# Patch embedding, quantised gated MLP and top-8 mixture of 32 experts

A Trainium2 kernel in raw Bass, and a series of changes to it. Each change is traced through the code, then its result is given.

The kernel handles 448 tokens as four groups of 112. It embeds and normalises them, runs a quantised gated MLP, and then routes each token to 8 of 32 experts. Each expert is a `Tile` of up to 128 rows: for every tile but `Tile(0)` the pool engine gathers rows of `rows_dram` into eight slots of `got`, the tensor engine multiplies them by weights held in twelve `slots`, and scatters add the weighted results into two DRAM sums. Tokens beyond an expert's first 128 are handled in lists of 32, four lists to a `Quad`, in a loop whose trip count is found at run time. Every engine has its own instruction stream, and named semaphores alone order the streams; at the end both sums and `h` are added into `result` and stored.

## The inputs

The reference program's inputs, by name, type and shape:

~~~text
x: float32 [64, 125, 64]
L0_tok_W: float32 [1024, 512]
L0_tok_b: float32 [512]
L0_tok_g1: float32 [1024]
L0_tok_b1: float32 [1024]
L0_tok_g2: float32 [512]
L0_tok_b2: float32 [512]
L0_attn_w_gate: float32 [2816, 512]
L0_attn_g_gate: float32 [512]
L0_attn_w_down: float32 [512, 1408]
L0_attn_g_down: float32 [1408]
L0_ffn_router_w: float32 [32, 512]
L0_ffn_w_gate: float32 [32, 512, 192]
L0_ffn_w_up: float32 [32, 512, 192]
L0_ffn_w_down: float32 [32, 192, 512]
~~~

## The kernel

This version passes the check below. Parts that the changes do not touch are left out, as marked.

~~~python
import concourse.bass as bass
from concourse import mybir
from contextlib import ExitStack
F32 = mybir.dt.float32
F32R = mybir.dt.float32r
BF16 = mybir.dt.bfloat16
F16 = mybir.dt.float16
I32 = mybir.dt.int32
ALU = mybir.AluOpType
ACT = mybir.ActivationFunctionType
AX = mybir.AxisListType
NB, NPATCH, TIN, FEAT = 64, 7, 16, 64
TOK = NB * NPATCH
NG, G = 4, TOK // 4
KIN = TIN * FEAT
KC = KIN // 128
D = 512
DC = D // 128
I1 = 1408
IC = I1 // 128
NE, TOPK, IE = 32, 8, 192
P = 128
LIST = 32
LEAD = 4
FAR = 6
NL = 96
ROW = D + NE
ROWS = P + TOK
IB = IE - P
WG = 2 * 4 * IE
WCOLS = WG + 2 * D
MAGIC = 1.5 * 2.0 ** 23
QUANT_MAGIC = MAGIC + 0x3E00
R = 12
NLIST = 8
EPS6, EPS5 = 1e-6, 1e-5
UNPICKED = 1024.0
N_ROOTS = 6 * NG
def sought_early(t):
    return Tile(2 * t + 3) if t in (1, 2) else None
def sought_in(t):
    n = 2 * t + LEAD if t < FAR - LEAD else t + FAR
    return Tile(n) if n < NE else Quad(0, n - NE) if n < NE + 2 else None
def wait(eng, sem, value):
    if isinstance(value, int) and value <= 0:
        return
    eng.wait_ge(sem, value)
class Tile:
    def __init__(self, t):
        self.t, self.slot, self.two, self.four, self.eight = t, t % R, t % 2, t % 4, t % 8
    def upto(self, d=0):
        return self.t + d + 1
    def loaded(self):
        return 16 * (self.t // R + 1)
    def gathered(self):
        return 16 * (self.t // 8 + (1 if self.eight else 0))
    def added(self):
        return 16 * (self.t // 2 + 1)
class Quad:
    def __init__(self, k, i):
        self.k, self.i, self.two, self.eight = k, i, i, i
    def upto(self, d=0):
        return 2 * self.k + (NE + self.i + d + 1)
    def first_list(self):
        return NLIST * self.k + 4 * self.i
    def lists(self, u):
        return R * self.k + (NE + 4 * self.i + u + 1)
    def slot_of(self, u):
        return (NE + 4 * self.i + u) % R
    def loaded(self, u):
        return 16 * self.k + 16 * ((NE + 4 * self.i + u) // R + 1)
    def rest_loaded(self):
        return 16 * self.k + 16
    def gathered(self):
        return 16 * self.k + 16 * (NE // 8 + self.i)
# ... lines 76 to 80 left out
def program(nc, x, w_tok, vecs, gb1, w_in, w_down, g_down, w_router, ffn, out):
    rows_dram = nc.dram_tensor("token_rows", (ROWS, ROW), F32).ap()
    acc_dram = [nc.dram_tensor(f"sum{n}", (ROWS, D), F32).ap() for n in range(2)]
    ctx = ExitStack()
    with ctx:
        def sb(name, shape, dt):
            return ctx.enter_context(nc.sbuf_tensor(name, shape, dt))
        def sem(name):
            return ctx.enter_context(nc.semaphore(name))
# ... lines 90 to 93 left out
        def early(cols):
            at[0] += cols
            assert at[0] <= 12 * D
            return scrap[:, at[0] - cols:at[0]]
# ... lines 98 to 114 left out
        def after(cols):
            spare[0] += cols
            assert spare[0] <= DC * I1
            return w_t32[:, spare[0] - cols:spare[0]]
# ... lines 119 to 214 left out
        ps = ctx.enter_context(nc.psum_tensor("ps", [128, 8, 512], F32))
        def bank(b, n=1):
            return ps[:, b:b + n, :].rearrange("p b c -> p (b c)")
        def q2t_parts(g):
            b, first = (6, 9) if g < 3 else (0, 6)
            return ((0, first), bank(b)), ((first, IC), bank(b + 1))
        def q1t_part(g):
            return ps[:, (4, 4, 7, 6)[g], 0:DC * G // 2]
        HALF = I1 // 2
        POOL_COLS = 5 * 128
        def gained(g):
            return 2 * g + 2 if g < NG - 1 else 2 * NG - 1
        def z_bank(g):
            return bank(7 if g < 3 else 2)[0:G, :]
        def low_half(t):
            return t.bitcast(F16)[:, 0::2]
        def got_at(s):
            return (s + 4) % 8
        def patch_bank(g, c):
            b = (0, 6)[g % 2]
            return ps[:, b + c // 4, (c % 4) * G:(c % 4 + 1) * G]
        def gate_up_of(n):
            return slots[n][:, 0:WG].rearrange("p (n c i) -> p n c i", n=2, c=4)
        def rest_rows(n):
            return slice(n % 2 * IB, (n % 2 + 1) * IB)
        def down_of(n):
            return slots[n][:, WG:WG + D]
        def down_rest_of(n):
            return slots[n][rest_rows(n), WG + D:WCOLS]
        def pair_rest_of(n):
            return slots[n - n % 2][rest_rows(n), WG + D:WCOLS]
# ... lines 246 to 317 left out
        sum_ready = sem("sum_ready")
        count_ready = sem("count_ready")
        place_ready = sem("place_ready")
        over_ready = sem("over_ready")
        start_done = sem("start_done")
        owner_ready = sem("owner_ready")
        tables_done = sem("tables_done")
        table_ready = sem("table_ready")
        table_read = sem("table_read")
        pick_ready = sem("pick_ready")
        owns_ready = sem("owns_ready")
        weight_ready = sem("weight_ready")
        where_ready = sem("where_ready")
        spread_done = sem("spread_done")
        y_last = sem("y_last")
        both_ready = sem("both_ready")
        fin_pool = sem("fin_pool")
        h_ready = sem("h_ready")
        place_done = sem("place_done")
        hit_ready = sem("hit_ready")
        idx_ready = sem("idx_ready")
        add_ready = sem("add_ready")
        gu_done = sem("gu_done")
        xt_done = sem("xt_done")
        xt_ready = sem("xt_ready")
        silu_ready = sem("silu_ready")
        hid_ready = sem("hid_ready")
        ht_done = sem("ht_done")
        ht_ready = sem("ht_ready")
        y_done = sem("y_done")
        y_ready = sem("y_ready")
        fin_ready = sem("fin_ready")
        out_done = sem("out_done")
        block = ctx.enter_context(nc.Block())
        ABS_COLS = (slice(0, 8), slice(8, 8 + DC))
        ABS_PART = [0, 3, 6, 9, 11, 14, 17, 20, 22]
        WIN_PART = [0, 6, 11, 17, 22]
        DOWN_PART = [0, 3, 6, 9, 11]
# ... lines 356 to 359 left out
        rows_v = rows_dram[0:TOK, :].rearrange("(p g) r -> p g r", g=NG)
        acc_v = [acc[0:TOK, :].rearrange("(p g) d -> p g d", g=NG) for acc in acc_dram]
        def bcast(v, n):
            return v.rearrange("(a n) -> a n", a=1).broadcast_to([G, n])
        @block.sync
        def _(sp):
            def load_x(g):
                sp.dma_start(xt[:, g, :], x_v[:, g, :]).then_inc(ld_x[g], 16)
            def load_down_piece(m):
                a, b = DOWN_PART[m], DOWN_PART[m + 1]
                sp.dma_start(w_down_raw[:, a:b, :], wdown_v[:, a:b, :]).then_inc(ld_wdown[m], 16)
# ... lines 371 to 377 left out
            def load_in_piece(n):
                a, b = WIN_PART[n], WIN_PART[n + 1]
                sp.dma_start(w_in_raw[:, a:b, :], win_v[:, a:b, :]).then_inc(ld_win[n], 16)
# ... lines 381 to 393 left out
            def load_expert(t):
                n, cols = t % R, WCOLS if t % 2 == 0 else WG + D
                sp.dma_start(slots[n][:, 0:cols], ffn[t, :, 0:cols]).then_inc(ld_gu[n], 16)
            def load_picked(e, n):
                sp.dma_start(slots[n][:, 0:WG + D], ffn[e, :, 0:WG + D]).then_inc(ld_gu[n], 16)
                sp.dma_start(down_rest_of(n), ffn[e, 0:IB, WG + D:WCOLS]).then_inc(ld_rest[n], 16)
# ... lines 400 to 419 left out
            sp.wait_ge(gate_ready, NG)
            sp.dma_start(rows_v[:, :, D:ROW], rows[:, :, D:ROW]).then_inc(rows_out, 16)
            sp.wait_ge(xt_done, 1)
            load_expert(11)
            for t in range(R, NE):
                sp.wait_ge(y_done, t - R + (1 if t % 2 else 2))
                load_expert(t)
            for k, n_pairs in pairs_of(sp, pairs_i, table_ready):
                for n in range(NLIST):
                    s = (NE + n) % R
                    e = sp.value_load(owner_row[0:1, bass.ds(NLIST * k + n, 1)], min_val=0, max_val=NE - 1)
                    sp.wait_ge(y_done, R * k + (NE - R + n + 1))
                    load_picked(bass.ds(e, 1), s)
            for n in range(2):
                sp.wait_ge(added[n], 16 * (NE // 2))
            for g in range(NG):
                for n in range(2):
                    sp.dma_start(part[n][:, g, :], acc_v[n][:, g, :]).then_inc(ld_part[n][g], 16)
            for g, fin, count in ((0, fin_pool, 1), (2, fin_ready, 1), (1, fin_pool, 2), (3, fin_ready, 2)):
                sp.wait_ge(fin, count)
                sp.dma_start(out_v[:, g, :], result[:, g, :]).then_inc(out_done, 16)
            sp.wait_ge(out_done, 16 * NG)
        @block.gpsimd
        def _(pool):
            chain = [0]
            def link(ins):
                chain[0] += 1
                ins.then_inc(pool_chain, 1)
                pool.wait_ge(pool_chain, chain[0])
            link(nc.gpsimd.memset(ones[:, :], 1.0))
            link(nc.gpsimd.memset(ident[:, :], 0.0))
            link(nc.gpsimd.affine_select(out=ident[:, :], in_=ident[:, :], compare_op=ALU.not_equal, fill=1.0,
                                         base=0, pattern=[[-1, 128]], channel_multiplier=1))
            link(nc.gpsimd.tensor_copy(ident16[:, :], ident[:, :]))
            nc.gpsimd.tensor_copy(ident_h[:, :], ident[:, :])
            link(nc.gpsimd.memset(unmask16[:, :], 0.0))
            nc.gpsimd.affine_select(out=unmask16[:, :], in_=unmask16[:, :], compare_op=ALU.not_equal, fill=-UNPICKED,
# ... lines 457 to 464 left out
            roots = [0]
            def root(count=1):
                for _ in range(count):
                    n = roots[0]
                    roots[0] += 1
                    pool.wait_ge(root_ready, n + 1)
                    nc.gpsimd.tensor_tensor(root_out[:, n:n + 1], root_in[:, n:n + 1], minus_half[:, :], ALU.pow
                                            ).then_inc(root_done, 1)
            def down_gain(g):
                if g == 0:
                    pool.wait_ge(ld_late, 32)
                pool.wait_ge(swi_ready, g + 1)
                if g >= 2:
                    pool.wait_ge(q2t_done, g - 1)
                for a, b in ((0, HALF), (HALF, I1)) if g < NG - 1 else ((0, POOL_COLS),):
                    nc.gpsimd.tensor_tensor(swg[:, g % 2, a:b], swi[:, g % 2, a:b], gdn_bc[:, a:b], ALU.mult
# ... lines 481 to 488 left out
            def routing_consts():
# ... lines 490 to 494 left out
                for t, pattern, base, mult in ((iota_e, [[0, 1]], 0, 1), (iota_e16, [[0, 1]], 0, 1), (iota_t, [[1, NL]], 0, 0),
                                               (token, [[1, NG], [NG, G]], -TOK, -1),
                                               (no_row, [[0, 1]], TOK, 1), (iota_p2, [[0, 1]], 0, 2),
                                               (iota_two, [[2, P]], 0, 0)):
                    nc.gpsimd.iota(t[:, :], pattern=pattern, base=base, channel_multiplier=mult,
                                   allow_small_or_imprecise_dtypes=True).then_inc(consts, 1)
            def levels_down(m):
                if m == 0:
                    pool.wait_ge(tot_read, 2)
                w = w_down_raw[:, DOWN_PART[m]:DOWN_PART[m + 1], :]
                nc.gpsimd.tensor_scalar(w, w, wscale[:, 1:2], MAGIC, ALU.mult, ALU.add).then_inc(pool_level_ready, 1)
            masks = order_masks()
            gains = [down_gain(g) for g in range(NG)]
# ... lines 508 to 528 left out
            root()
            next(gains[3])
            root(1 + NG)
            nc.gpsimd.memset(place[:, :], 0.0).then_inc(consts, 1)
            def gather(m, nth=None):
                s = m.eight
                pool.wait_ge(idx_ready, nth or m.upto())
                if isinstance(m, Tile) and m.t == LEAD:
                    pool.wait_ge(share_done, 1)
                if isinstance(m, Quad) and not isinstance(m.k, int):
                    pool.wait_ge(hid_ready, m.upto(-2))
                else:
                    wait(pool, hid_ready, m.upto(-8))
                pool.sem_inc(gather_go, 1)
                rows_ = bass.IndirectOffsetOnAxis(ap=idx[:, s:s + 1], axis=0)
                if isinstance(m, Tile) and m.t <= 8:
                    nc.gpsimd.indirect_dma_start(got[:, got_at(s), :], None, rows_dram[:, :], rows_).then_inc(ld_got[s], 16)
                else:
                    nc.gpsimd.indirect_dma_start(got[:, got_at(s), :], None, rows_dram[:, :], rows_, bounds_check=TOK - 1,
                                                 oob_is_err=False).then_inc(ld_got[s], 16)
            def scatter(m):
                if m.t == NE - 1:
                    pool.wait_ge(y_last, 1)
                else:
                    pool.wait_ge(y_ready, m.upto())
                pool.wait_ge(add_ready, m.upto())
                if m.t >= 2:
                    pool.wait_ge(added[m.two], m.added() - 16)
                pool.sem_inc(scatter_go, 1)
                nc.gpsimd.indirect_dma_start(acc_dram[m.two][:, :],
                                             bass.IndirectOffsetOnAxis(ap=add_idx[:, m.eight:m.eight + 1], axis=0),
                                             y[:, m.four, :], None, compute_op=ALU.add).then_inc(added[m.two], 16)
            pool.wait_ge(rows_out, 16 * (NG + 2))
            for t in range(1, LEAD):
                gather(Tile(t), t)
            pool.wait_ge(sums_ready, 16 * 2 * (NG + 1))
            for t in range(NE):
                for m in (sought_early(t), sought_in(t)):
                    if m:
                        gather(m)
                if t % 2 and t >= 3:
                    scatter(Tile(t - 3))
                    scatter(Tile(t - 2))
            scatter(Tile(NE - 2))
            scatter(Tile(NE - 1))
            for k, n_pairs in pairs_of(pool, pairs_i, table_ready):
                for i in range(2):
                    gather(Quad(k + 1, i))
            for g in range(NG):
                for n in range(2):
                    pool.wait_ge(ld_part[n][g], 16)
                nc.gpsimd.tensor_tensor(part[0][:, g, :], part[0][:, g, :], part[1][:, g, :], ALU.add).then_inc(both_ready, 1)
            pool.wait_ge(both_ready, 2)
            pool.wait_ge(h_ready, 4 * n_pairs + 2)
            for g in range(2):
                nc.gpsimd.tensor_tensor(result[:, g, :], part[0][:, g, :], h[:, g, :], ALU.add).then_inc(fin_pool, 1)
            for i in range(2):
                pool.wait_ge(ld_got[i], 16 * n_pairs + 16 * (NE // 8 + i))
        @block.scalar
        def _(act):
            act.dma_start(vec_row, vecs.rearrange("(a n) -> a n", a=1)).then_inc(ld_vec, 16)
            act.dma_start(gb_c[:, :], gb1).then_inc(ld_patch, 16)
            def spread(n):
                act.wait_ge(bc_done, n)
                dst = (None, g2_bc, b2_bc, gin_bc)[n]
                nc.scalar.activation(dst[:, :], bank(2 + n)[0:G, :], ACT.Copy).then_inc(bc_ready, 1)
            def patch_half(g):
                act.wait_ge(t1_done, g + 1)
                if g == 0:
                    act.wait_ge(ld_patch, 16)
                if g >= 2:
                    act.wait_ge(tok_done, g - 1)
                for c in range(KC // 2):
# ... lines 602 to 604 left out
            def prepare(n, func):
                nc.scalar.activation(warm_out[:, n:n + 1], ones[0:1, 0:1], func)
            scrapped = []
            def scrap(sem_, count):
                if scrapped:
                    act.wait_ge(*scrapped.pop())
                scrapped.append((sem_, count))
            def abs_in(n):
                act.wait_ge(ld_win[n // 2], 16)
# ... lines 614 to 703 left out
            def copy_last_q2t(n):
                act.wait_ge(q2t_done, NG + n)
                act.wait_ge(q2t_ready, NG + n - 1)
                copy_part(NG - 1, n).then_inc(q2t_ready, 1)
# ... lines 708 to 745 left out
            act.wait_ge(consts, 13)
            nc.scalar.activation(place[0:NE, :], bank(0)[0:NE, 0:TOK], ACT.Copy).then_inc(place_ready, 1)
            prepare(2, ACT.Silu)
            def x_turned(m):
                act.wait_ge(xt_done, m.upto())
                nc.scalar.activation(x_t[:, m.two, :, :], bank(2 + m.two).rearrange("p (c t) -> p c t", c=4), ACT.Copy
                                     ).then_inc(xt_ready, 1)
            def silu(m):
                wait(act, hid_ready, m.upto(-1))
                nc.scalar.activation(sg[:, :], bank(m.two)[:, 0:IE], ACT.Silu).then_inc(silu_ready, 1)
# ... lines 756 to 760 left out
            def y_list_out(m):
                act.wait_ge(y_done, m.lists(3))
                nc.scalar.activation(y_list[:, m.i, :], bank(4 + m.i), ACT.Copy).then_inc(y_ready, 1)
# ... lines 764 to 790 left out
        def _(pe):
            def transpose_patch(g):
# ... lines 793 to 798 left out
                last.then_inc(t1_done, 1)
            def keep_busy(count, b=3):
                for _ in range(count):
                    nc.tensor.matmul(bank(b)[:, 0:TOK], ident16[0:G, :], before[:, 0, :], start=True, stop=True)
# ... lines 803 to 898 left out
            def transpose_last_q2(n):
                pe.wait_ge(scaled_ready, NG + n)
                turn_part(NG - 1, n).then_inc(q2t_done, 1)
# ... lines 902 to 981 left out
            def rank(g):
                pe.wait_ge(mask_ready, g + 1)
                nc.tensor.matmul(bank(0)[0:NE, g * G:(g + 1) * G], mask[:, g, :], unmask16[:, :], start=False, stop=False)
                return nc.tensor.matmul(bank(0)[0:NE, 0:TOK], mask[:, g, :], before[:, g, :], start=False, stop=g == NG - 1)
# ... lines 986 to 996 left out
            def place_row(m):
                pe.wait_ge(idx_ready, m.upto(-1))
                nc.tensor.matmul(bank(7)[:, 0:TOK], ident16[:, m.t:m.t + 1].broadcast_to([128, 128]), place[:, :],
                                 start=True, stop=True).then_inc(place_done, 1)
            def place_lists(m):
                pe.wait_ge(idx_ready, m.upto(-1))
                pe.wait_ge(pick_ready, 2 * m.k + (m.i + 1))
                nc.tensor.matmul(bank(7)[:, TOK:TOK + NE], pick[:, m.i, :], ident_h[0:NE, 0:NE], start=True, stop=True)
                nc.tensor.matmul(bank(7)[:, 0:TOK], pick[:, m.i, :], place[0:NE, :], start=True, stop=True).then_inc(place_done, 1)
            def gate_up(m):
                wg = gate_up_of(m.slot)
# ... lines 1008 to 1014 left out
            def gate_up_lists(m, first=0, end=4):
                if first == 0:
                    pe.wait_ge(xt_ready, m.upto())
                    pe.wait_ge(hid_ready, m.upto(-2))
                for c in range(first, end):
                    for u in range(4):
                        n, rows_ = m.slot_of(u), slice(u * LIST, (u + 1) * LIST)
                        if c == 0:
                            pe.wait_ge(ld_gu[n], m.loaded(u))
                        last = nc.tensor.matmul(bank(m.two)[rows_, 0:2 * IE].rearrange("p (n i) -> p n i", n=2),
                                                x_t[:, m.two, c, rows_], gate_up_of(n)[:, :, c, :], start=c == 0, stop=c == 3)
                        if c == 3:
                            last.then_inc(gu_done, R - NLIST + 1 if m.i == 1 and u == 3 else 1)
            first_tile = Tile(0)
            def turn_ranks():
                for g in range(NG):
                    last = nc.tensor.matmul(bank(2)[0:G, 4 + g:5 + g], place[:, g * G:(g + 1) * G], ident_h[:, 0:1],
                                            start=True, stop=True)
                last.then_inc(rank_turned, 1)
            def choose_rows():
                for g in range(NG):
                    pe.wait_ge(chosen_ready, g + 1)
                    last = nc.tensor.matmul(bank(3), chosen[:, g, :], rows[:, g, 0:D], start=g == 0, stop=g == NG - 1)
                last.then_inc(chosen_done, 1)
            def choose_shares():
                pe.wait_ge(gate_ready, NG)
                pe.wait_ge(count_ready, 1)
                for g in range(NG):
                    last = nc.tensor.matmul(bank(1)[:, 16:17], chosen[:, g, :], rows[:, g, D:D + 1], start=g == 0, stop=g == NG - 1)
                last.then_inc(share_done, 1)
            def first_place(t, b):
                nc.tensor.matmul(bank(b)[:, 0:TOK], ident16[:, t:t + 1].broadcast_to([128, 128]), place[:, :],
                                 start=True, stop=True).then_inc(place_done, 1)
            def transpose_x(m):
                if m is first_tile:
                    pe.wait_ge(chosen_out, 1)
                else:
                    pe.wait_ge(ld_got[m.eight], m.gathered())
                wait(pe, xt_ready, m.upto(-2))
                for c in range(4):
                    last = nc.tensor.transpose(bank(2 + m.two)[:, c * P:(c + 1) * P], got[:, got_at(m.eight), c:D:4], ident[:, :])
                last.then_inc(xt_done, 1)
            def down_two(t):
# ... lines 1058 to 1061 left out
                for m in (Tile(t), Tile(t + 1)):
                    rows_ = rest_rows(m.slot)
                    nc.tensor.matmul(bank(4 + m.two), h_t[rows_, m.two, 1, :], pair_rest_of(m.slot), start=False, stop=True
                                     ).then_inc(y_done, 1)
            def down_lists(m, first=0, end=2):
                if first == 0:
                    pe.wait_ge(ht_ready, m.upto())
                    pe.wait_ge(y_ready, m.upto(-2 - m.i))
                    pe.wait_ge(y_last, 1)
                for c in range(first, end):
                    for u in range(4):
                        n, rows_ = m.slot_of(u), slice(u * LIST, (u + 1) * LIST)
                        if c == 0:
                            pe.wait_ge(ld_rest[n], m.rest_loaded())
                            nc.tensor.matmul(bank(4 + m.two)[rows_, :], h_t[:, m.two, 0, rows_], down_of(n), start=True, stop=False)
                        else:
                            nc.tensor.matmul(bank(4 + m.two)[rows_, :], h_t[rest_rows(n), m.two, 1, rows_], down_rest_of(n),
                                             start=False, stop=True
                                             ).then_inc(y_done, R - NLIST + 1 if m.i == 1 and u == 3 else 1)
            def transpose_h(m):
                pe.wait_ge(hid_ready, m.upto())
                wait(pe, ht_ready, m.upto(-1))
                nc.tensor.transpose(bank(6)[:, 0:P], hid[:, m.two, 0:P], ident[:, :])
                if isinstance(m, Tile):
                    a = P - IB * m.two
                    last = nc.tensor.transpose(bank(6)[:, P:2 * P], hid[:, m.two, a:a + P], ident[:, :])
                else:
                    nc.tensor.transpose(bank(6)[:, P:2 * P], hid[:, m.two, P - IB:IE], ident[:, :])
                    last = nc.tensor.transpose(bank(6)[0:IB, P:2 * P], hid[:, m.two, P:IE], ident[:, :])
                last.then_inc(ht_done, 1)
            def spread_lists(two):
                for g, i in ((0, 0), (1, 0), (0, 1), (2, 0), (1, 1), (3, 0), (2, 1), (3, 1)):
                    m = two[i]
                    if g == 0:
                        pe.wait_ge(y_ready, m.upto(-1))
                        pe.wait_ge(where_ready, 2 * m.k + (m.i + 1))
                    last = nc.tensor.matmul(bank(g)[0:G, :], where[:, m.i, g * G:(g + 1) * G], y_list[:, m.i, :],
                                            start=m.i == 0, stop=m.i == 1)
                    if m.i == 1:
                        last.then_inc(spread_done, 1)
# ... lines 1102 to 1121 left out
            for t in range(NE):
                if t and t + 1 < NE:
                    transpose_x(Tile(t + 1))
                if sought_early(t):
# ... lines 1126 to 1133 left out
                else:
                    m = sought_in(t)
                    if isinstance(m, Tile):
                        place_row(m)
                    elif m:
                        place_lists(m)
                    gate_up(Tile(t))
                if t and t % 2 == 0:
                    transpose_h(Tile(t - 1))
                if t % 2 == 0:
# ... lines 1144 to 1156 left out
            for i in range(2):
                transpose_x(Quad(0, i))
            transpose_h(Tile(NE - 1))
            down_two(NE - 2)
            for k, n_pairs in pairs_of(pe, pairs_i, table_ready):
                a, b = Quad(k, 0), Quad(k, 1)
                pe.wait_ge(h_ready, 4 * k + 4)
                gate_up_lists(a)
                gate_up_lists(b, 0, 3)
                transpose_h(a)
                gate_up_lists(b, 3, 4)
                down_lists(a, 0, 1)
                transpose_h(b)
                place_lists(Quad(k + 1, 0))
                down_lists(a, 1, 2)
                down_lists(b, 0, 1)
                place_lists(Quad(k + 1, 1))
                down_lists(b, 1, 2)
                spread_lists((a, b))
                pe.wait_ge(h_ready, 4 * k + 8)
                for i in range(2):
                    transpose_x(Quad(k + 1, i))
        @block.vector
        def _(dve):
            chain = [0]
            def mark(ins):
                chain[0] += 1
                ins.then_inc(dve_chain, 1)
                return chain[0]
            def link(ins):
                dve.wait_ge(dve_chain, mark(ins))
            def moments(src, n, slot):
                for c in range(n // 512):
# ... lines 1190 to 1192 left out
            PATCH, TOKEN, HIDDEN, ROWS_ = (k * NG for k in range(4))
            def mean(kind, g):
                return mv[:, kind + g, 0:1]
            def variance(kind, g):
                return mv[:, kind + g, 1:2]
            powers = [0]
            def ask_power(src, scale, eps):
                n = powers[0]
                powers[0] += 1
                nc.vector.tensor_scalar(root_in[:, n:n + 1], src, scale, eps, ALU.mult, ALU.add).then_inc(root_ready, 1)
                return n
            def get_power(n):
                dve.wait_ge(root_done, n + 1)
                return root_out[:, n:n + 1]
            patch_n, token_n, hidden_n = [0] * NG, [0] * NG, [0] * NG
            def patch_moments(g):
                dve.wait_ge(ld_x[g], 16)
                moments(xt[:, g, :], KIN, PATCH + g)
                patch_n[g] = ask_power(variance(PATCH, g), 1.0, EPS6)
            def patch_norm(g):
                nc.vector.tensor_scalar(xt[:, g, :], xt[:, g, :], mean(PATCH, g), get_power(patch_n[g]), ALU.subtract, ALU.mult
                                        ).then_inc(xhat_ready, 1)
            def patch_half(g):
# ... lines 1216 to 1220 left out
                for c in range(KC // 2, KC):
                    last = nc.vector.tensor_scalar(patch_t[g % 2][:, c, :], patch_bank(g, c), gb_c[:, c:c + 1],
                                                   gb_c[:, KC + c:KC + c + 1], ALU.mult, ALU.add)
                last.then_inc(patch_dve, 1)
            def quant_scale(which, g, norm):
# ... lines 1226 to 1229 left out
            def token_moments(g):
                dve.wait_ge(tok_done, g + 1)
                moments(bank(2 + g % 2)[0:G, :], D, TOKEN + g)
                token_n[g] = ask_power(variance(TOKEN, g), 1.0, EPS6)
            normed, gated, largest, scaled = [0] * NG, [0] * NG, [0] * NG, [0] * NG
            def token_gain(g):
                dve.wait_ge(bc_ready, 1)
                nc.vector.scalar_tensor_tensor(h[:, g, :], bank(2 + g % 2)[0:G, :], mean(TOKEN, g), g2_bc[:, :],
                                               ALU.subtract, ALU.mult).then_inc(tok_read, 1)
            def token_norm(g):
                dve.wait_ge(bc_ready, 2)
                dve.wait_ge(tok_read, g + 1)
                normed[g] = mark(nc.vector.scalar_tensor_tensor(h[:, g, :], h[:, g, :], get_power(token_n[g]), b2_bc[:, :],
                                                                ALU.mult, ALU.add))
            def hidden_moments(g):
                dve.wait_ge(dve_chain, normed[g])
                moments(h[:, g, :], D, HIDDEN + g)
                hidden_n[g] = ask_power(variance(HIDDEN, g), 1.0 + EPS6, EPS5 * EPS6)
# ... lines 1248 to 1253 left out
            def hidden_largest(g):
                dve.wait_ge(dve_chain, gated[g])
                largest[g] = mark(nc.vector.tensor_reduce(amax[:, g:g + 1], h_work[:, g % 2, :], AX.X, ALU.max,
                                                          apply_absolute_value=True))
# ... lines 1258 to 1261 left out
            def quantise1(g):
                dve.wait_ge(dve_chain, scaled[g])
                work = h_work[:, g % 2, :]
                nc.vector.tensor_scalar(work, work, fscale[:, g:g + 1], QUANT_MAGIC, ALU.mult, ALU.add).then_inc(q1_ready, 1)
            def weight_scale(which, size, nth):
                dve.wait_ge(tot_done, nth)
# ... lines 1268 to 1272 left out
            def product_scale(g):
                nc.vector.tensor_scalar(deq[:, g:g + 1], amax[:, g:g + 1], 1.0 / 127.0, wmean[0:G, 0:1], ALU.mult, ALU.mult
                                        ).then_inc(scales_ready, 1)
            def levels(n):
                w = w_in_raw[:, 2 * n:2 * n + 2, :]
                nc.vector.tensor_scalar(w, w, wscale[:, 0:1], MAGIC, ALU.mult, ALU.add).then_inc(level_ready, 1)
            def value_part(g):
                v = swi[:, g % 2, :]
# ... lines 1281 to 1285 left out
            def ask_norm2(g):
                dve.wait_ge(ssq2_ready, g + 1)
                norm2[g] = ask_power(ssq[:, 4 + g:5 + g], 1.0 / I1, EPS6)
# ... lines 1289 to 1312 left out
            def row_norm(g):
                moments(h[:, g, :], D, ROWS_ + g)
                return ask_power(variance(ROWS_, g), 1.0, EPS5)
            def row(g, n):
                nc.vector.tensor_scalar(rows[:, g, 0:D], h[:, g, :], mean(ROWS_, g), get_power(n), ALU.subtract, ALU.mult
                                        ).then_inc(row_ready, 1)
            def top(g):
# ... lines 1320 to 1323 left out
                link(nc.vector.max(top8[:, g, :], row))
                nc.vector.tensor_scalar(neg_max[:, g:g + 1], top8[:, g, 0:1], -1.0, None, ALU.mult).then_inc(max_ready, 1)
                link(nc.vector.match_replace(zapped[:, :], top8[:, g, :], row, -3.0e38))
                nc.vector.tensor_tensor(mask[:, g, :], zapped[:, :], row, ALU.not_equal).then_inc(mask_ready, 1)
# ... lines 1328 to 1426 left out
            dve.wait_ge(count_done, 1)
            nc.vector.tensor_scalar(count[:, :], bank(1)[0:NE, 0:1], 1.0, -float(P), ALU.mult, ALU.add).then_inc(count_ready, 1)
            def find(m, b=7, nth=None):
                s = m.eight
                nth = nth or m.upto()
                mine = iota_p2[:, 0:1]
                if isinstance(m, Quad):
                    q = 2 * m.k + m.i
                    mine = sought[:, q:q + 1] if isinstance(q, int) else sought[:, bass.ds(q, 1)]
                dve.wait_ge(place_done, nth)
                if isinstance(m, Quad):
                    nc.vector.tensor_copy(owns[:, m.i, :], bank(7)[:, TOK:TOK + NE]).then_inc(owns_ready, 1)
                nc.vector.scalar_tensor_tensor(hit[:, :], bank(b)[:, 0:TOK], mine, token[:, :], ALU.is_equal, ALU.mult,
                                               accum_out=idx_f[:, s:s + 1]).then_inc(hit_ready, 1)
                dve.wait_ge(hit_ready, nth)
                nc.vector.tensor_scalar(idx[:, s:s + 1], idx_f[:, s:s + 1], no_row[:, 0:1], None, ALU.add).then_inc(idx_ready, 1)
            def keep(m):
                if m.t >= 8:
# ... lines 1445 to 1455 left out
            def list_counts():
                dve.wait_ge(count_ready, 1)
                link(nc.vector.tensor_scalar(n_over[:, :], count[:, :], 1.0 / LIST, 0.5 - 0.5 / LIST, ALU.mult, ALU.add))
                link(nc.vector.tensor_scalar(n_over[:, :], n_over[:, :], MAGIC, -MAGIC, ALU.add, ALU.add))
                nc.vector.tensor_scalar(n_over[:, :], n_over[:, :], 0.0, None, ALU.max).then_inc(over_ready, 1)
            def list_owners():
                dve.wait_ge(start_done, 1)
                link(nc.vector.tensor_scalar(pairs_f[:, :], bank(6)[0:1, 2 * P + 1:2 * P + 2], 0.125, 0.4375, ALU.mult, ALU.add))
                nc.vector.tensor_copy(start[:, :], bank(6)[0:NE, 2 * P:2 * P + 1]).then_inc(table_read, 1)
                dve.wait_ge(table_read, 1)
                link(nc.vector.tensor_scalar(pairs_f[:, :], pairs_f[:, :], MAGIC, -MAGIC, ALU.add, ALU.add))
                nc.vector.tensor_scalar(pairs_i[:, :], pairs_f[:, :], 1.0, None, ALU.max).then_inc(table_ready, 1)
                link(nc.vector.tensor_scalar(t_a[:, :], iota_t[:, :], start[:, 0:1], None, ALU.subtract))
                link(nc.vector.tensor_scalar(t_b[:, :], t_a[:, :], 0.0, None, ALU.is_ge))
                link(nc.vector.scalar_tensor_tensor(t_b[:, :], t_a[:, :], n_over[:, 0:1], t_b[:, :], ALU.is_lt, ALU.mult))
                nc.vector.tensor_copy(owner[:, :], t_b[:, :])
                nc.vector.scalar_tensor_tensor(shift[:, :], t_a[:, :], 2.0 * LIST, t_b[:, :], ALU.mult, ALU.mult
                                               ).then_inc(owner_ready, 1)
            def pick_lists(m):
                n = m.first_list()
                cols = slice(n, n + 4) if isinstance(n, int) else bass.ds(n, 4)
                nc.vector.tensor_copy(pick[:, m.i, :].rearrange("e (n o) -> e n o", o=LIST),
                                      owner[:, cols].rearrange("e (n o) -> e n o", o=1).broadcast_to([NE, 4, LIST])
                                      ).then_inc(pick_ready, 1)
            def list_sought():
                dve.wait_ge(tables_done, 1)
                for u in range(4):
                    rows_ = slice(u * LIST, (u + 1) * LIST)
                    nc.vector.tensor_scalar(sought[rows_, :], bank(6)[rows_, 2 * P + u:2 * P + NL:4], iota_p2[rows_, 0:1],
                                            2.0 * (P - u * LIST), ALU.add, ALU.add)
                nc.vector.tensor_copy(owner_row[:, :], bank(6)[0:1, 2 * P + NL:2 * P + 2 * NL]).then_inc(table_ready, 1)
                dve.wait_ge(table_ready, 2)
            dve.wait_ge(rank_turned, 1)
            dve.wait_ge(consts, 12)
            for g in range(NG):
                nc.vector.tensor_scalar(chosen[:, g, :], iota_two[:, :], bank(2)[0:G, 4 + g:5 + g], None, ALU.is_equal
                                        ).then_inc(chosen_ready, 1)
            for nth, (t, b) in enumerate(((1, 4), (2, 5), (3, 6), (0, 7)), 1):
                find(Tile(t), b, nth)
            dve.wait_ge(share_done, 1)
            nc.vector.tensor_copy(got[:, got_at(0), D:D + 1], bank(1)[:, 16:17]).then_inc(share_ready, 1)
            for t in range(NE):
                m = Tile(t)
                if sought_early(t):
                    find(sought_early(t))
                elif t and sought_in(t):
                    find(sought_in(t))
                if t and t % 2 == 0:
                    turn_back(Tile(t - 1))
                if t:
                    dve.wait_ge(ld_got[m.eight], m.gathered())
                else:
                    dve.wait_ge(share_ready, 1)
# ... lines 1509 to 1515 left out
                if t == 8:
                    list_sought()
                    for i in range(2):
                        pick_lists(Quad(0, i))
                    dve.sem_inc(h_ready, 4)
                if t % 2 == 0:
                    turn_back(m)
# ... lines 1523 to 1527 left out
            nc.vector.tensor_copy(y[:, m.four, :], bank(4 + m.two)).then_inc(y_last, 1)
            for k, n_pairs in pairs_of(dve, pairs_i, table_ready):
                two = [Quad(k, 0), Quad(k, 1)]
                for m in two:
                    nc.vector.tensor_scalar(where[:, m.i, :], token[:, :], idx_f[:, m.i:m.i + 1], None, ALU.is_equal
                                            ).then_inc(where_ready, 1)
                    dve.wait_ge(where_ready, 2 * k + (m.i + 1))
                    pick_lists(Quad(k + 1, m.i))
                for m in two:
                    dve.wait_ge(ld_got[m.eight], m.gathered())
                    dve.wait_ge(owns_ready, 2 * k + (m.i + 1))
                    nc.vector.scalar_tensor_tensor(gate_junk[:, m.i, :], got[:, got_at(m.eight), D:ROW], 1.0, owns[:, m.i, :],
                                                   ALU.mult, ALU.mult, accum_out=gate_w[:, m.i:m.i + 1]).then_inc(weight_ready, 1)
                    dve.wait_ge(weight_ready, 2 * k + (m.i + 1))
                for m in two:
                    weigh(m, gate_w[:, m.i:m.i + 1])
                    turn_back(m)
                for i in range(2):
                    find(Quad(k + 1, i))
                def grown(g):
                    dve.wait_ge(spread_done, 4 * k + (g + 1))
                    nc.vector.tensor_tensor(h[:, g, :], h[:, g, :], bank(g)[0:G, :], ALU.add).then_inc(h_ready, 1)
                for g in range(NG):
                    grown(g)
            for g in range(2, NG):
                dve.wait_ge(both_ready, g + 1)
                dve.wait_ge(h_ready, 4 * n_pairs + (g + 1))
                nc.vector.tensor_tensor(result[:, g, :], part[0][:, g, :], h[:, g, :], ALU.add).then_inc(fin_ready, 1)
def laid_out(x, w_tok, b_tok, g1, b1, g2, b2, w_in, g_in, w_down, g_down, w_router, we_gate, we_up, we_down):
    import numpy as np
    rest = np.zeros((NE, P, D), we_down.dtype)
    rest[:, 0:IB] = we_down[:, P:IE]
    rest[0::2, IB:P] = we_down[1::2, P:IE]
    return {
        "in_x": x[:, 0:NPATCH * TIN, :].reshape(TOK, KIN),
        "in_tok_w": w_tok,
        "in_vecs": np.concatenate([b_tok, g2, b2, g_in]),
        "in_gb1": np.concatenate([g1.reshape(128, KC), b1.reshape(128, KC)], axis=1),
        "in_mlp_w_in": w_in.reshape(22, 128, DC, 128).transpose(3, 0, 2, 1).reshape(128, 22 * D),
        "in_mlp_w_down": w_down.T.reshape(IC, 128, D).transpose(1, 0, 2).reshape(128, IC * D),
# ... lines 1568 to 1571 left out
_ARGS = ["x", "L0_tok_W", "L0_tok_b", "L0_tok_g1", "L0_tok_b1", "L0_tok_g2", "L0_tok_b2", "L0_attn_w_gate",
         "L0_attn_g_gate", "L0_attn_w_down", "L0_attn_g_down", "L0_ffn_router_w", "L0_ffn_w_gate", "L0_ffn_w_up",
         "L0_ffn_w_down"]
def kernel(**inputs):
# ... lines 1576 to 1580 left out
    for name, a in laid_out(*[np.asarray(inputs[n]) for n in _ARGS]).items():
        arrays[name] = np.ascontiguousarray(a)
        args.append(nc.dram_tensor(name, a.shape, mybir.dt.from_np(a.dtype), kind="ExternalInput").ap())
    out = nc.dram_tensor("out_0", (NB, NPATCH, D), F32, kind="ExternalOutput").ap()
# ... lines 1585 to 1588 left out
~~~

## The check

Each version is built for the chip and then run in the instruction-level simulator with its race detector on. The run must end, and the outputs must be finite and agree with the reference within bounds. A version can fail by a data race (a PSUM bank conflict among them), a semaphore race, a deadlock, NaN or inf, wrong values, a read of memory that it has not written, or a refusal by the build. The simulator fills memory that was never written with NaN and refuses most reads of bytes that still belong to an earlier tile.

## Change 1, to the kernel above

This one passes the check and is taken as given; some later changes start from it.

~~~diff
--- before.py
+++ after.py
@@ -331,7 +331,6 @@
         spread_done = sem("spread_done")
         y_last = sem("y_last")
         both_ready = sem("both_ready")
-        fin_pool = sem("fin_pool")
         h_ready = sem("h_ready")
         place_done = sem("place_done")
         hit_ready = sem("hit_ready")
@@ -432,11 +431,10 @@
                     load_picked(bass.ds(e, 1), s)
             for n in range(2):
                 sp.wait_ge(added[n], 16 * (NE // 2))
+                for g in range(NG):
+                    sp.dma_start(part[n][:, g, :], acc_v[n][:, g, :]).then_inc(ld_part[n][g], 16)
             for g in range(NG):
-                for n in range(2):
-                    sp.dma_start(part[n][:, g, :], acc_v[n][:, g, :]).then_inc(ld_part[n][g], 16)
-            for g, fin, count in ((0, fin_pool, 1), (2, fin_ready, 1), (1, fin_pool, 2), (3, fin_ready, 2)):
-                sp.wait_ge(fin, count)
+                sp.wait_ge(fin_ready, g + 1)
                 sp.dma_start(out_v[:, g, :], result[:, g, :]).then_inc(out_done, 16)
             sp.wait_ge(out_done, 16 * NG)
         @block.gpsimd
@@ -578,10 +576,6 @@
                 for n in range(2):
                     pool.wait_ge(ld_part[n][g], 16)
                 nc.gpsimd.tensor_tensor(part[0][:, g, :], part[0][:, g, :], part[1][:, g, :], ALU.add).then_inc(both_ready, 1)
-            pool.wait_ge(both_ready, 2)
-            pool.wait_ge(h_ready, 4 * n_pairs + 2)
-            for g in range(2):
-                nc.gpsimd.tensor_tensor(result[:, g, :], part[0][:, g, :], h[:, g, :], ALU.add).then_inc(fin_pool, 1)
             for i in range(2):
                 pool.wait_ge(ld_got[i], 16 * n_pairs + 16 * (NE // 8 + i))
         @block.scalar
@@ -1169,9 +1163,8 @@
                 transpose_h(b)
                 place_lists(Quad(k + 1, 0))
                 down_lists(a, 1, 2)
-                down_lists(b, 0, 1)
+                down_lists(b)
                 place_lists(Quad(k + 1, 1))
-                down_lists(b, 1, 2)
                 spread_lists((a, b))
                 pe.wait_ge(h_ready, 4 * k + 8)
                 for i in range(2):
@@ -1549,7 +1542,7 @@
                     nc.vector.tensor_tensor(h[:, g, :], h[:, g, :], bank(g)[0:G, :], ALU.add).then_inc(h_ready, 1)
                 for g in range(NG):
                     grown(g)
-            for g in range(2, NG):
+            for g in range(NG):
                 dve.wait_ge(both_ready, g + 1)
                 dve.wait_ge(h_ready, 4 * n_pairs + (g + 1))
                 nc.vector.tensor_tensor(result[:, g, :], part[0][:, g, :], h[:, g, :], ALU.add).then_inc(fin_ready, 1)
~~~

## Change 2, to the kernel above

~~~diff
--- before.py
+++ after.py
@@ -1038,7 +1038,6 @@
                 last.then_inc(chosen_done, 1)
             def choose_shares():
                 pe.wait_ge(gate_ready, NG)
-                pe.wait_ge(count_ready, 1)
                 for g in range(NG):
                     last = nc.tensor.matmul(bank(1)[:, 16:17], chosen[:, g, :], rows[:, g, D:D + 1], start=g == 0, stop=g == NG - 1)
                 last.then_inc(share_done, 1)
~~~

The change removes the wait on `count_ready` from `choose_shares`, which leaves the wait on `gate_ready` in front of its matmuls into `bank(1)[:, 16:17]`. Two things are to be checked: whether the vector engine's read of `bank(1)[0:NE, 0:1]` into `count` is ordered before those matmuls by another wait such as `chosen_ready`, and whether their `start` flag leaves every `bank(1)` value still needed intact.

On the vector queue `count` is computed from `bank(1)[0:NE, 0:1]` with `.then_inc(count_ready, 1)`, and the four `chosen[:, g, :]` writes stand behind it. The matmuls of `choose_shares` read all four. `count_ready` fires before the first of them is written, so it never covered these operands. `pe.wait_ge(chosen_ready, g + 1)` in `choose_rows` does, up to 4, and the kernel above passes the race detector with these reads. The Trainium skill's page "PSUM — Partial Sum Buffer" calls the vector queue strict FIFO. A tensor engine placed after the `chosen` writes is therefore also after the `count` read.

The group covers 128 partitions, so `start=g == 0` clears the written-bits of bank 1 in all four quadrants. That page says that bits are cleared and data kept, that only the tensor engine changes bits, and that matmuls complete in program order. The diff moves no matmul, so each one meets the same bits: g = 0 overwrites column 16 and g = 1 to 3 add. Column 0 is already in `count`, and column 16 is copied out only after `share_done`.

Verdict: it passes the check.

Result: the version passed the check.

## Change 3, on top of change 1

~~~diff
--- before.py
+++ after.py
@@ -539,7 +539,7 @@
                     wait(pool, hid_ready, m.upto(-8))
                 pool.sem_inc(gather_go, 1)
                 rows_ = bass.IndirectOffsetOnAxis(ap=idx[:, s:s + 1], axis=0)
-                if isinstance(m, Tile) and m.t <= 8:
+                if isinstance(m, Tile) and m.t < 8:
                     nc.gpsimd.indirect_dma_start(got[:, got_at(s), :], None, rows_dram[:, :], rows_).then_inc(ld_got[s], 16)
                 else:
                     nc.gpsimd.indirect_dma_start(got[:, got_at(s), :], None, rows_dram[:, :], rows_, bounds_check=TOK - 1,
~~~

The change sends the gather of `Tile(8)` through the bounds-checked form, which skips out-of-range indices, where it previously used the unchecked form. Two things are to be checked: whether every element of `got[:, got_at(0), :]` read for `Tile(8)` has been written even in rows the gather skips, and whether whatever such rows hold stays out of the sums that reach `out`.

`got_at(0)` is 4, and `Tile(0)` uses that slot without a gather. Its features come from `rows[:, g, 0:D]` through `choose_rows`, and its only share from `got[:, got_at(0), D:D + 1]`. Tiles 1 to 7 gather into slots 5, 6, 7, 0, 1, 2 and 3. The gather of `Tile(8)` is thus the first that fills slot 4 with all `ROW` = 544 columns.

A row p without a token keeps `idx` = 448 + p from `no_row`. The unchecked form fetched that row, since `ROWS` is 576. With `bounds_check=TOK - 1`, 447, it is skipped. 3584 picks over 32 experts average 112 of 128 rows, and every row past expert 8's count keeps column D + 8 unwritten. That column is the expert's share, used as a per-row weight, so the vector engine reads NaN there.

`acc_v` covers only rows 0 to 447, and Tiles 9 to 31 already leave older, finite rows in place. That separation comes after the weighing, where the NaN is already an operand. On a chip those bytes would be leftovers, and finite ones would stay out of `out`.

Verdict: it produces NaN or inf.

Result: the version produced NaN or inf.

~~~text
NonfiniteError: scrap has 9 nan elements, 7.03125%
~~~

## Change 4, on top of change 1

~~~diff
--- before.py
+++ after.py
@@ -1032,7 +1032,6 @@
                 last.then_inc(chosen_done, 1)
             def choose_shares():
                 pe.wait_ge(gate_ready, NG)
-                pe.wait_ge(count_ready, 1)
                 for g in range(NG):
                     last = nc.tensor.matmul(bank(1)[:, 16:17], chosen[:, g, :], rows[:, g, D:D + 1], start=g == 0, stop=g == NG - 1)
                 last.then_inc(share_done, 1)
~~~

The change deletes the `count_ready` wait from `choose_shares`, so that function itself waits only on `gate_ready` before writing `bank(1)[:, 16:17]`. Two things are to be checked: whether the `chosen_ready` waits in `choose_rows` come first and imply that `count` has been read out of `bank(1)`, and whether clearing `bank(1)`'s written-bits with `start` disturbs no accumulation or value still in use there.

`choose_shares` takes `chosen[:, g, :]` as an operand of each of its four matmuls. The vector engine writes `chosen` after the instruction that turns `bank(1)[0:NE, 0:1]` into `count`, with `dve.wait_ge(rank_turned, 1)` between them. The deleted wait was satisfied by the earlier instruction, so it could not order the `chosen` operands. `choose_rows` waits for `chosen_ready` at 1, 2, 3 and 4, and the version it starts from passes the race detector with `chosen` read this way. Vector instructions run in strict FIFO order, as the Trainium skill's page "PSUM — Partial Sum Buffer" states. Being after the last `chosen` write means being after the read of column 0.

In bank 1 the four matmuls target column 16 over 128 partitions, and `start` is set for g = 0 only. That page states that `first_mm` clears bits over the bank and leaves bytes alone. Tensor-engine order and flags are untouched by the diff, so every accumulation in bank 1 finds the bits it found with the wait. The count has been consumed, and `share_done` guards the later copy of `bank(1)[:, 16:17]`.

Verdict: it passes the check.

Result: the version passed the check.
